# A change to a kernel

A Trainium2 kernel in raw Bass. Each change is traced through the code before it is run; then its result is given, and at the end why.

## The kernel

This version passes the check below. Parts that the changes do not touch are left out, as marked.

~~~python
import concourse.bass as bass
from concourse import mybir
from contextlib import ExitStack
BATCHES, SEQ, D = 16, 256, 256
HEADS, DK = 16, 16
EXPERTS, INNER = 8, 1024
P = 128
TOKENS = BATCHES * SEQ
HC = D // P
QT = SEQ // P
SLOT = 32
GROUPS = HEADS * SLOT // P
# ... lines 13 to 23 left out
COMB = D
TOKCOL = D + EXPERTS
# ... lines 26 to 30 left out
WCOLS = 3 * HC * INNER
# ... lines 32 to 39 left out
def build_program(nc, x, ctxT, wq, wk, wv, wo, bq, bk, bv, bo, confT, conf_b, wealth, g_attn, g_ffn,
                  gate_T, up_T, down_T, ident, tri, expert_row, expert_no, token_no, ones_at, pick_rows, pad_rows, out):
    disp = nc.dram_tensor("dispatched", [EXPERTS * REGION, ROW], fp32, kind="Internal").ap()
    with ExitStack() as keep:
        def sb(stack, name, shape, dt=fp32):
            return stack.enter_context(nc.sbuf_tensor(name, shape, dt))
# ... lines 46 to 60 left out
        *attention, attention_over = attention_stage(nc, sb, sem, load_third, stage, disp, out, x, ctxT, wq, wk, wv, wo,
# ... lines 62 to 66 left out
        def _(sp):
            attention[0](sp)
            experts[0](sp)
# ... lines 70 to 85 left out
class Alone:
    def __init__(self, eng, name, seen):
        self.eng, self.seen, self.register = eng, seen, eng.alloc_register(name)
    def wait_ge(self, semaphore, value):
        if not isinstance(value, int):
            self.eng.reg_mov(self.register, value)
            value = self.register
        self.eng.wait_ge(*self.seen)
        self.eng.wait_ge(semaphore, value)
def attention_stage(nc, sb_in, sem, load_third, stage, disp, out, x, ctxT, wq, wk, wv, wo,
                    bq, bk, bv, bo, confT, conf_b, wealth, g_attn, g_ffn, ident, tri,
                    expert_row, expert_no, token_no, ones_at, pick_rows, pad_rows, idn, pads, s_padded, counts, tiles):
    with ExitStack() as own:
        def sb(name, shape, dt=fp32):
            return sb_in(own, name, shape, dt)
        x_all = sb("x_all", [P, BATCHES, QT, D])
        cT = [sb(f"ctxT{i}", [P, HC, SEQ]) for i in range(2)]
        wq_s = sb("wq_s", [P, HC, D])
# ... lines 104 to 109 stand in the diff
        bo_s = sb("bo_s", [P, D])
        conf_s = sb("conf_s", [P, HC, EXPERTS])
        cb_s = sb("cb_s", [P, QT, EXPERTS])
        wealth_s = sb("wealth_s", [P, QT, EXPERTS])
        eoff = sb("eoff", [P, QT, EXPERTS])
        eno = sb("eno", [P, QT, EXPERTS])
        tok = sb("tok", [P, BATCHES * QT], i32)
        tri_s = sb("tri_s", [P, P])
        before = sb("before", [P, P], f32r)
        ones = sb("ones", [P, P], f32r)
        gates = sb("gates", [P, 2])
        tg = sb("tg", [P, 2])
        minus_half = sb("minus_half", [P, QT])
        stats = sb("stats", [P, QT, 6])
# ... lines 124 to 130 left out
        xn = sb("xn", [P, QT, D])
        xT = sb("xT", [P, HC, SEQ])
        dense = {what: sb(f"{what}_dense", [P, HC, SEQ]) for what in "QK"}
        high = {what: sb(f"{what}_high", [P, HC, SEQ], f32r) for what in "QK"}
        rest = {what: sb(f"{what}_rest", [P, HC, SEQ], f32r) for what in "QK"}
        q = [sb(f"queries{i}", [P, HPAIRS, SEQ], f32r) for i in range(2)]
        k = [sb(f"keys{i}", [P, HPAIRS, SEQ], f32r) for i in range(2)]
        picks = {what: sb(f"picks_{what}", [P, QT, P], f32r) for what in ("Q high", "Q rest", "K high", "K rest")}
        ones_row = sb("ones_row", [P, 1])
        max_neg = sb("max_neg", [P, QT, HEADS])
        max_rows = sb("max_rows", [HEADS, SEQ], f32r)
        v = [sb(f"values{i}", [P, QT, HEADS, SLOT]) for i in range(2)]
        probs = [sb(f"probs{i}", [P, HPG, QT, SEQ]) for i in range(2)]
        oS = sb("oS", [P, GROUPS, SEQ])
        rsum = sb("rsum", [P, QT, HEADS])
        on = sb("on", [P, QT, D])
        oT = sb("oT", [P, HC, SEQ])
        row = [sb(f"row{i}", [P, QT, ROW]) for i in range(2)]
        x2T = sb("x2T", [P, HC, SEQ])
# ... lines 150 to 154 left out
        bqs = sb("bqs", [P, HC])
# ... lines 156 to 163 left out
        ed = sb("ed", [P, QT])
        w1 = sb("w1", [P, QT])
        s8 = sb("s8", [P, QT, EXPERTS])
        sum2 = sb("sum2", [P, QT])
        c8 = sb("c8", [P, QT, EXPERTS])
        w2 = sb("w2", [P, QT])
        posf = sb("posf", [P, 2, QT])
        posi = sb("posi", [P, 2, QT], i32)
        scores = own.enter_context(nc.psum_tensor("scores", [P, HPP * QT, SEQ], fp32))
        maxps = own.enter_context(nc.psum_tensor("maxps", [P, 2, QT, SEQ], fp32))
        pv = own.enter_context(nc.psum_tensor("pv", [P, 512], fp32))
        misc = own.enter_context(nc.psum_tensor("misc", [P, MISC, 2, 256], fp32))
        names = """x_loaded x_rest_loaded ctx_loaded consts_loaded pads_loaded pads_stored consts_made constants_ready
            misc_written ln_stats ln_chain ln_scaled ln_done ln2_chain ln2_stats ln2_scaled
# ... lines 178 to 184 stand in the diff
        BACK = ["TO0", "TO1", "TN", "WO", "TX2", "LG"]
        FULL = ["V", "TO0", "TO1", "K", "TX", "TN", "WO", "RK", "Q", "TX2", "MT", "LG"]
        class Use:
            def __init__(self, order, before, rounds=None):
                self.order, self.before = order, before
                self.phase, self.rounds = (before % MISC, before // MISC) if rounds is None else (0, rounds)
            def place(self, what):
                n = self.phase + self.order.index(what)
                return n % MISC, self.rounds + n // MISC
            def bank(self, what):
                return misc[:, self.place(what)[0]]
            def freed(self, what):
                return misc_read[self.place(what)[0]]
            def free(self, eng, what):
                n, uses = self.place(what)
                if not (isinstance(uses, int) and uses == 0):
                    eng.wait_ge(misc_read[n], uses)
            def written(self, eng, what):
                eng.wait_ge(s["misc_written"], self.before + (self.order.index(what) + 1))
# ... lines 204 to 208 left out
        def units_before(b):
            last = isinstance(b, int) and b == BATCHES - 1
            return b * len(UNITS) + (2 * len(STACKS) if not last else len(STACKS))
        def unit(b, what):
            order = [n for n in UNITS if n not in STACKS] if isinstance(b, int) and b >= BATCHES - 2 else UNITS
            return units_before(b) + order.index(what)
        def has_two_homes(b):
            return isinstance(b, int) and b == BATCHES - 1
# ... lines 217 to 224 left out
        PRO0 = Use(["TX", "K", "Q"], 0)
        PRO1 = Use(["V", "TX", "K", "Q", "MT"], after_all(PRO0))
# ... lines 227 to 235 left out
        ITER14 = Use(without(AHEAD), after_all(full_use(BATCHES - 3)))
# ... lines 237 to 239 left out
        def over_batches(eng, body):
            body(0, 0, ITER0, True, True, False, False)
            body(1, 1, ITER1, True, True, True, False)
            with eng.Fori(1, BATCHES // 2 - 1) as i:
                for b, par in ((i * 2, 0), (i * 2 + 1, 1)):
                    body(b, par, full_use(b), True, True, True, True)
            body(BATCHES - 2, 0, ITER14, False, True, True, True)
            body(BATCHES - 1, 1, ITER15, False, False, True, True)
        def of_batch(b, t):
            return x_all[:, bass.ds(b, 1), t, :].rearrange("p o d -> p (o d)")
        def is_first(b):
            return isinstance(b, int) and b == 0
# ... lines 252 to 260 left out
        def attention_over(eng):
            eng.wait_ge(s["counted"], 1)
            eng.wait_ge(s["second_ready"], BATCHES + 1)
            eng.wait_ge(s["scattered"], BATCHES * 16 * 2 * QT)
            eng.wait_ge(s["x2_stored"], 16 * BATCHES)
# ... lines 266 to 272 left out
        def sync_attention(sp):
            def load_x(b, loaded="x_loaded"):
                sp.dma_start(x_all[:, b], x[b].rearrange("(t p) d -> p t d", p=P)).then_inc(s[loaded], 16)
            def load(of_all, name):
                for to, of in of_all:
                    sp.dma_start(to, of).then_inc(s[name], 16)
            def load_ctx(b, par):
                if not is_first(b):
                    sp.wait_ge(s["ctx_loaded"], b * 16)
                sp.dma_start(cT[par][:], ctxT[bass.ds(b, 1)].rearrange("o (c p) s -> p (o c) s", p=P)).then_inc(s["ctx_loaded"], 16)
            load_x(0)
            first = ((idn[:], ident), (wk_s[:], wk.rearrange("(c p) n -> p c n", p=P)), (bk_s[:], bk),
# ... lines 285 to 287 left out
            load_ctx(0, 0)
            load(first[1:], "first_loaded")
            load(((probs[0][:, :, 0, :], pick_rows),), "picks_loaded")
            load_ctx(1, 1)
            sp.wait_ge(s["x_loaded"], 16)
            load_x(1)
            consts = ((wv_s[:], wv.rearrange("(c p) n -> p c n", p=P)), (bv_s[:], bv),
# ... lines 295 to 299 left out
            assert len(consts) == NCONST
            load(consts, "consts_loaded")
            load(((pads[:], pad_rows),), "pads_loaded")
            def store_shift(b, par, use):
                use.read(sp, "MT")
                for u in range(HPP):
                    row_ = u * STACK + SHIFT
                    sp.dma_start(q[par][row_:row_ + 1].bitcast(fp32), max_rows[u * HPAIRS:(u + 1) * HPAIRS].bitcast(fp32)).then_inc(s["shifted"], 16)
            for b in range(2, BATCHES):
                load_x(b, "x_rest_loaded")
            store_shift(0, 0, PRO1)
            sp.wait_ge(s["pads_loaded"], 16)
            sp.dma_start(out[TOKENS:], pads[:, 0:D]).then_inc(s["pads_stored"], 16)
            def store_residual(b, use):
                use.read(sp, "WO")
# ... lines 315 to 323 stand in the diff
                    store_shift(b + 1, 1 - par, use)
            over_batches(sp, body)
            store_residual(BATCHES - 1, EPILOGUE)
            pad_experts(sp, range(0, EXPERTS, 2))
            sp.wait_ge(s["x2_stored"], 16 * BATCHES)
            sp.wait_ge(s["pads_stored"], 16)
        def tensor_attention(pe):
            mm = nc.tensor.matmul
            def turn(source, what, use):
                use.free(pe, what)
                for t in range(QT):
                    for c in range(HC):
                        last = nc.tensor.transpose(use.bank(what)[:, c, t * P:(t + 1) * P], source[:, t, c * P:(c + 1) * P], idn[:])
                last.then_inc(s["misc_written"], 1)
# ... lines 338 to 340 left out
            def project(weights, source, what, use):
                use.free(pe, what)
                for o in range(HC):
                    for c in range(HC):
                        last = mm(use.bank(what)[:, o, :], weights[:, c, o * P:(o + 1) * P], source[:, c, :], start=c == 0, stop=c == HC - 1)
                last.then_inc(s["misc_written"], 1)
            def project_q(use):
                use.read(pe, "TX")
                project(wq_s, xT, "Q", use)
            def project_k(b, par, use):
                pe.wait_ge(s["ctx_loaded"], b * 16 + 16)
                project(wk_s, cT[par], "K", use)
            def project_v(par, use):
                use.free(pe, "V")
# ... lines 355 to 360 stand in the diff
                    pe.wait_ge(s["unit_read"], n)
            def stack(b, what, c, n):
                if c == 0:
                    pe.wait_ge(s["q_split" if what == "Q" else "k_split"], b + 1)
                write_unit(n)
                for i in range(QT):
                    for part, source in (("high", high), ("rest", rest)):
                        for half in range(HPP):
                            r = slice(half * STACK, (half + 1) * STACK)
                            last = mm(scores[:, half * QT + i, :], picks[f"{what} {part}"][r, i, :], source[what][r, c, :],
                                      start=part == "high", stop=part == "rest")
                last.then_inc(s["unit_written"], 1)
            def max_scores(b, par, pair, units):
                if pair == 0:
                    pe.wait_ge(s["unit_read"], units)
                if not (is_first(b) and pair == 0):
                    pe.wait_ge(s["max_taken"], b * HPAIRS + pair)
                for t in range(QT):
                    for u in range(HPP):
                        r = slice(u * STACK, u * STACK + SHIFT)
                        last = mm(maxps[:, u, t, :], q[par][r, pair, t * P:(t + 1) * P], k[par][r, pair, :], start=True, stop=True)
                last.then_inc(s["max_scored"], 1)
            def turn_maxima(b, use):
                pe.wait_ge(s["max_taken"], b * HPAIRS + HPAIRS)
                use.free(pe, "MT")
                for t in range(QT):
                    last = nc.tensor.transpose(use.bank("MT")[0:HEADS, 0, t * P:(t + 1) * P], max_neg[:, t, :], idn[:])
                last.then_inc(s["misc_written"], 1)
            def score(b, par, pair):
                if pair == 0:
                    pe.wait_ge(s["shifted"], b * (16 * HPP) + 16 * HPP)
                if has_two_homes(b) and pair > 0:
                    if pair == 1:
                        pe.wait_ge(s["max_taken"], BATCHES * HPAIRS)
# ... lines 395 to 398 left out
                for t in range(QT):
                    for u in range(HPP):
                        r = slice(u * STACK, (u + 1) * STACK)
                        last = mm(to[:, u * QT + t, :], k[par][r, pair, t * P:(t + 1) * P], q[par][r, pair, :],
                                  start=True, stop=True)
                last.then_inc(s["unit_written"], 1)
            def weigh(b, par, g):
                pe.wait_ge(s["unit_read"], unit(b, f"S{2 * g + 1}") + 1)
                if not (is_first(b) and g == 0):
                    pe.wait_ge(s["pv_read"], b * GROUPS + g)
                for t in range(QT):
                    for j in range(HPG):
                        last = mm(pv[j * SLOT:(j + 1) * SLOT, 0:SEQ], v[par][:, t, g * HPG + j, :], probs[g % 2][:, j, t, :],
                                  start=t == 0, stop=t == QT - 1)
                last.then_inc(s["pv_done"], 1)
            def turn_heads(b, t, use):
                if t == 0:
                    pe.wait_ge(s["pv_read"], b * GROUPS + GROUPS)
                use.free(pe, f"TO{t}")
                for g in range(GROUPS):
                    last = nc.tensor.transpose(use.bank(f"TO{t}")[:, g // 2, (g % 2) * P:(g % 2 + 1) * P], oS[:, g, t * P:(t + 1) * P], idn[:])
                last.then_inc(s["misc_written"], 1)
# ... lines 421 to 423 left out
            def attn_out(use):
                use.read(pe, "TN")
                use.free(pe, "WO")
                for t in range(QT):
                    for c in range(HC):
                        last = mm(use.bank("WO")[:, t, :], oT[:, c, t * P:(t + 1) * P], wo_s[:, c, :], start=c == 0, stop=c == HC - 1)
                last.then_inc(s["misc_written"], 1)
# ... lines 431 to 433 left out
            def logits(use):
                use.read(pe, "TX2")
                use.free(pe, "LG")
                for t in range(QT):
                    for c in range(HC):
                        last = mm(use.bank("LG")[:, t, 0:EXPERTS], x2T[:, c, t * P:(t + 1) * P], conf_s[:, c, :], start=c == 0, stop=c == HC - 1)
                last.then_inc(s["misc_written"], 1)
            def ranks(b, use):
                pe.wait_ge(s["masks_ready"], b + 1)
                use.free(pe, "RK")
                for t in range(QT):
                    mm(use.bank("RK")[:, t, 0:EXPERTS], before[:], m12[:, t, :], start=True, stop=False)
                    if t == 1:
                        mm(use.bank("RK")[:, t, 0:EXPERTS], ones[:], m12[:, 0, :], start=False, stop=False)
                    last = mm(use.bank("RK")[:, t, 0:EXPERTS], ones[:], macc[:], start=False, stop=True)
                last.then_inc(s["misc_written"], 1)
# ... lines 450 to 461 left out
            turn_x(1, PRO1)
            max_scores(0, 0, 0, len(STACKS))
            project_k(1, 1, PRO1)
            max_scores(0, 0, 1, len(STACKS))
            project_q(PRO1)
            for pair in range(2, HPAIRS):
                max_scores(0, 0, pair, len(STACKS))
                if pair < 6:
                    stack_first(1, STACKS[pair - 2])
            turn_maxima(0, PRO1)
            def body(b, par, use, ahead, nxt, back, late):
                def max_of_next(pair):
                    if nxt:
                        max_scores(b + 1, 1 - par, pair, units_before(b))
# ... lines 476 to 483 stand in the diff
                score(b, par, 0)
# ... lines 485 to 492 stand in the diff
                    turn_x(b + 2, use)
                if back:
                    turn_normed(use)
                score(b, par, 2)
                weigh(b, par, 0)
                score(b, par, 3)
                max_of_next(3)
                if back:
                    attn_out(use)
                score(b, par, 4)
                max_of_next(4)
                if late:
                    ranks(b - 2, use)
                stack_ahead("K0")
                weigh(b, par, 1)
                score(b, par, 5)
                if ahead:
                    project_q(use)
                max_of_next(5)
                score(b, par, 6)
                weigh(b, par, 2)
                max_of_next(6)
                score(b, par, 7)
                if back:
                    turn_x2(b - 1, 1 - par, use)
                max_of_next(7)
                stack_ahead("K1")
                weigh(b, par, 3)
                if nxt:
                    turn_maxima(b + 1, use)
                stack_ahead("Q0")
# ... lines 524 to 529 stand in the diff
            turn_heads(last_batch, 1, EPILOGUE)
            turn_normed(EPILOGUE)
            attn_out(EPILOGUE)
            ranks(last_batch - 1, EPILOGUE)
            turn_x2(last_batch, last_batch % 2, EPILOGUE)
            logits(EPILOGUE)
            ranks(last_batch, EPILOGUE2)
            pe.wait_ge(s["rows_ready"], BATCHES)
            EPILOGUE2.free(pe, "COUNT")
            mm(EPILOGUE2.bank("COUNT")[:, 0, 0:EXPERTS], ones[:], macc[:], start=True, stop=True).then_inc(s["misc_written"], 1)
        def scalar_attention(act):
            def exps(b, pair):
                act.wait_ge(s["unit_written"], unit(b, f"S{pair}") + 1)
                g = pair // 2
                if not (is_first(b) and g < 2):
# ... lines 545 to 558 left out
            def norm_x2(b, par):
                act.wait_ge(s["ln2_scaled"], b + 1)
                if not (isinstance(b, int) and b < 2):
                    act.wait_ge(s["scattered"], (b - 1) * (16 * 2 * QT))
                for t in range(QT):
                    nc.scalar.activation(row[par][:, t, 0:D], of_batch(b, t), ACT.Identity, bias=shift2[:, t:t + 1],
                                         scale=rstd2[:, t:t + 1]).then_inc(s["ln2_done"], 1)
            def read_whole(to, what, use):
                use.written(act, what)
                nc.scalar.activation(to, use.bank(what)[:], ACT.Copy).then_inc(use.freed(what), 1)
            def read_dense(b, what, bias, scale, use):
                use.written(act, what)
                if not is_first(b):
                    act.wait_ge(s["q_split" if what == "Q" else "k_split"], b)
                for c in range(HC):
                    last = nc.scalar.activation(dense[what][:, c, :], use.bank(what)[:, c, :], ACT.Identity, bias=bias[:, c:c + 1], scale=scale)
# ... lines 575 to 577 left out
            def read_k(b, use):
                read_dense(b, "K", bk_s, 1.0, use)
            def read_pv(b, g):
                act.wait_ge(s["pv_done"], b * GROUPS + (g + 1))
                nc.scalar.activation(oS[:, g, :], pv[:, 0:SEQ], ACT.Copy).then_inc(s["pv_read"], 1)
# ... lines 583 to 588 left out
            def high_part(b, what, use):
                use.read(act, what)
                if not is_first(b):
                    act.wait_ge(s["unit_written"], first_stack_unit(b - 1, what + "1") + 1)
                nc.scalar.activation(high[what][:], dense[what][:], ACT.Copy).then_inc(s["high_chain"], 1)
# ... lines 594 to 596 left out
            for b, use in ((0, PRO0), (1, PRO1)):
# ... lines 598 to 600 left out
                high_part(b, "K", use)
# ... lines 602 to 608 left out
            def body(b, par, use, ahead, nxt, back, late):
                def stack_ahead(what):
                    if ahead:
                        read_stack(par, what[0], int(what[1]), unit(b, what))
                if ahead:
# ... lines 614 to 616 left out
                if ahead:
# ... lines 618 to 630 left out
                if ahead:
# ... lines 632 to 647 left out
            second_weight(BATCHES - 2)
            norm_x2(BATCHES - 1, (BATCHES - 1) % 2)
            read_whole(x2T[:], "TX2", EPILOGUE)
            sigmoid(EPILOGUE)
            second_weight(BATCHES - 1)
            nc.scalar.activation(ez[:], z[:], ACT.Silu).then_inc(s["second_ready"], 1)
            pad_experts(act, range(1, EXPERTS, 2))
        def vector_attention(dve):
            V = nc.vector
            alone = Alone(dve, "dve_awaited", (s["x_loaded"], 16))
# ... lines 658 to 660 left out
            def stats_x(b):
                if isinstance(b, int) and b < 2:
                    dve.wait_ge(s["x_loaded"], b * 16 + 16)
                else:
                    dve.wait_ge(s["x_rest_loaded"], 16 * (BATCHES - 2))
                if not is_first(b):
                    alone.wait_ge(s["ln_stats"], b)
                link = chain(alone, "ln_chain", QT, b)
                for t in range(QT):
                    link(V.bn_stats(stats[:, t, :], of_batch(b, t)))
                if not is_first(b):
                    alone.wait_ge(s["ln_done"], b * QT)
# ... lines 673 to 675 left out
            def norm_heads(b, t, use):
                use.written(dve, f"TO{t}")
                heads = use.bank(f"TO{t}")[:].rearrange("p a (h c) -> p (a h) c", c=SLOT)
                V.reciprocal(rsum[:, t, :], heads[:, :, DK]).then_inc(s["sums_inverted"], 1)
                dve.wait_ge(s["sums_inverted"], b * QT + (t + 1))
                V.tensor_tensor(on[:, t, :].rearrange("p (h d) -> p h d", d=DK), heads[:, :, 0:DK],
                                rsum[:, t, :].unsqueeze(2).to_broadcast([P, HEADS, DK]), ALU.mult).then_inc(use.freed(f"TO{t}"), 1)
            def residual(b, use):
                use.written(dve, "WO")
                dve.wait_ge(s["bias_added"], b + 1)
                if not is_first(b):
                    dve.wait_ge(s["ln2_done"], b * QT)
                xb = x_all[:, bass.ds(b, 1)].rearrange("p o t d -> p (o t d)")
                V.scalar_tensor_tensor(xb, use.bank("WO")[:].rearrange("p t d -> p (t d)"), tg[:, 0:1], xb,
                                       ALU.mult, ALU.add).then_inc(use.freed("WO"), 1)
                use.read(alone, "WO")
                link = chain(alone, "ln2_chain", QT, b)
                for t in range(QT):
                    link(V.bn_stats(stats2[:, t, :], of_batch(b, t)))
# ... lines 695 to 700 stand in the diff
                    last = V.tensor_tensor(v[par][:, t, :, 0:DK], use.bank("V")[:, t, :].rearrange("p (h d) -> p h d", d=DK),
                                           bv_s[:].rearrange("p (h d) -> p h d", d=DK), ALU.add)
                last.then_inc(use.freed("V"), 1)
            def maxima(b, pair):
                dve.wait_ge(s["max_scored"], b * HPAIRS + (pair + 1))
                to = max_neg[:].rearrange("p t (u n) -> p u t n", u=HPP)[:, :, :, pair]
                V.tensor_reduce(to, maxps[:], AX.X, ALU.max, negate=True).then_inc(s["max_taken"], 1)
            def read_maxima(b, use):
                use.written(dve, "MT")
                if not is_first(b):
                    dve.wait_ge(s["shifted"], b * (16 * HPP))
                V.tensor_copy(max_rows[:], use.bank("MT")[0:HEADS, 0, :]).then_inc(use.freed("MT"), 1)
            def read_logits(b, use):
                use.written(dve, "LG")
                V.tensor_tensor(z[:], use.bank("LG")[:, :, 0:EXPERTS], cb_s[:], ALU.add).then_inc(use.freed("LG"), 1)
# ... lines 716 to 726 left out
            def second_choice(b):
# ... lines 728 to 730 left out
                V.tensor_tensor(dv[:], v2[:], v1[:], ALU.subtract)
# ... lines 732 to 736 left out
            def positions(b, par, use):
                use.written(dve, "RK")
                if not is_first(b):
                    dve.wait_ge(s["scattered"], b * (16 * 2 * QT))
                V.tensor_tensor(u8[:], use.bank("RK")[:, :, 0:EXPERTS], eoff[:], ALU.add).then_inc(use.freed("RK"), 1)
# ... lines 742 to 761 left out
            def rest_part(b, what):
                dve.wait_ge(s["high_chain"], b * 2 + (1 if what == "K" else 2))
                V.tensor_tensor(rest[what][:], dense[what][:], high[what][:].bitcast(fp32),
                                ALU.subtract).then_inc(s["q_split" if what == "Q" else "k_split"], 1)
            stats_x(0)
            dve.wait_ge(s["picks_loaded"], 16)
            for n, what in enumerate("QK"):
                for m, part in enumerate(("high", "rest")):
# ... lines 770 to 773 left out
            V.memset(v[1][:], 1.0)
            V.memset(macc[:].bitcast(fp32), 0.0)
            rest_part(0, "K")
            for rows in row:
                V.memset(rows[:, :, D:], 0.0)
            rest_part(0, "Q")
            V.memset(ones[:].bitcast(fp32), 1.0).then_inc(s["constants_ready"], 1)
            dve.wait_ge(s["constants_ready"], 1)
            dve.wait_ge(s["consts_loaded"], 16 * NCONST)
            dve.wait_ge(s["consts_made"], 2)
            V.tensor_copy(before[:], tri_s[:])
            read_v(0, PRO1)
            for pair in range(HPAIRS):
                maxima(0, pair)
                if pair == 1:
# ... lines 789 to 794 stand in the diff
                    if nxt:
                        maxima(b + 1, pair)
                if ahead:
                    stats_x(b + 2)
                if nxt:
                    read_v(1 - par, use)
                max_of_next(0)
                if back:
                    norm_heads(b - 1, 0, use)
                max_of_next(1)
                if back:
                    norm_heads(b - 1, 1, use)
                max_of_next(2)
                if late:
                    first_choice(b - 2)
# ... lines 810 to 820 left out
                if nxt:
# ... lines 822 to 825 left out
            b = BATCHES - 1
# ... lines 827 to 836 left out
            EPILOGUE2.written(dve, "COUNT")
            link = chain(dve, "count_chain", 2, 0)
            link(V.tensor_copy(counts[:], EPILOGUE2.bank("COUNT")[:, 0, 0:EXPERTS]))
            link(V.tensor_scalar(tiles[:], EPILOGUE2.bank("COUNT")[:, 0, 0:EXPERTS], float(TILE - 1 - FIRST), None, ALU.add))
            V.tensor_single_scalar(tiles[:], tiles[:], TILE.bit_length() - 1, ALU.arith_shift_right).then_inc(s["counted"], 1)
            dve.wait_ge(s["counted"], 1)
        def gpsimd_attention(pool):
            G = nc.gpsimd
            alone = Alone(pool, "pool_awaited", (s["half_made"], 1))
            def scale_of(b, name, stats_ready, mv_, rstd_, shift_, done):
                alone.wait_ge(s[stats_ready], b + 1)
                link = chain(alone, name, 3, b)
                link(G.tensor_scalar(rstd_[:], mv_[:, :, 1], EPS, None, ALU.add))
                link(G.tensor_tensor(rstd_[:], rstd_[:], minus_half[:], ALU.pow))
                link(G.tensor_tensor(shift_[:], mv_[:, :, 0], rstd_[:], ALU.mult))
                G.tensor_scalar(shift_[:], shift_[:], -1.0, None, ALU.mult).then_inc(s[done], 1)
            def scale_x(b):
                scale_of(b, "scale_chain", "ln_stats", mv, rstd, shift, "ln_scaled")
            def add_bias(b):
# ... lines 856 to 861 stand in the diff
                    alone.wait_ge(s["unit_written"], units)
                G.tensor_copy(high[what][:], dense[what][:]).then_inc(s["high_chain"], 1)
                alone.wait_ge(s["high_chain"], b * 2 + (1 if what == "K" else 2))
                G.tensor_tensor(rest[what][:], dense[what][:], high[what][:].bitcast(fp32),
                                ALU.subtract).then_inc(s["q_split" if what == "Q" else "k_split"], 1)
            def scatter(b, par):
                alone.wait_ge(s["rows_ready"], b + 1)
                for t in range(QT):
                    for c in range(2):
                        pool.indirect_dma_start(disp, bass.IndirectOffsetOnAxis(posi[:, c, t:t + 1], axis=0),
                                                row[par][:, t, :], None).then_inc(s["scattered"], 16)
            G.memset(minus_half[:], -0.5).then_inc(s["half_made"], 1)
            pool.wait_ge(s["half_made"], 1)
            scale_x(0)
            scale_x(1)
            pool.wait_ge(s["first_loaded"], 16 * NFIRST)
            pool.wait_ge(s["ctx_loaded"], 32)
# ... lines 879 to 881 left out
            pool.wait_ge(s["consts_made"], 2)
            G.tensor_scalar(bo_s[:], bo_s[:], tg[:, 0:1], None, ALU.mult).then_inc(s["values_made"], 1)
            pool.wait_ge(s["values_made"], 1)
            add_bias(0)
            add_bias(1)
            def body(b, par, use, ahead, nxt, back, late):
                if ahead:
                    scale_x(b + 2)
                    split(b + 2, "K", use, units_before(b) + (UNITS.index("K1") + 1 - len(UNITS)))
                if back:
                    scale_of(b - 1, "scale2_chain", "ln2_stats", mv2, rstd2, shift2, "ln2_scaled")
                if ahead:
                    split(b + 2, "Q", use, units_before(b))
                if late:
# ... lines 896 to 901 stand in the diff
            scatter(BATCHES - 1, (BATCHES - 1) % 2)
        return sync_attention, tensor_attention, scalar_attention, vector_attention, gpsimd_attention, attention_over
def expert_stage(nc, sb_in, sem, load_third, disp, out, idn, tiles, stage, s_stage, s_hi, s_split, s_padded, attention_over):
    with ExitStack() as own:
        def sb(name, shape, dt=fp32):
            return sb_in(own, name, shape, dt)
        stages = [stage] + [sb(f"stage{i}", [P, WCOLS]) for i in range(1, STAGES)]
        split = sb("w_split", [P, 2, WCOLS], f32r)
        hi, lo = split[:, 0, :], split[:, 1, :]
        xg = sb("xg", [P, TT, ROW])
        x_hi = sb("x_hi", [P, HC, TILE], f32r)
        x_lo = sb("x_lo", [P, HC, TILE], f32r)
        x_full = sb("x_full", [P, HC, FIRST])
        silu = [sb(f"silu{i}", [P, 2, TILE]) for i in range(2)]
# ... lines 916 to 921 left out
        y = sb("y", [P, TT, D])
        y_rest = sb("y_rest", [P, TT, D])
# ... lines 924 to 926 left out
        turned = own.enter_context(nc.psum_tensor("turned", [P, HC, TILE], fp32))
# ... lines 928 to 954 left out
        def weights(of, mat):
            return of[:, mat * third:(mat + 1) * third].rearrange("p (c n) -> p c n", c=IC if mat == 2 else HC)
        def wait_stage(eng, e, n):
            eng.wait_ge(s_stage[e % STAGES][n], 16 * (e // STAGES + 1))
        def over_tiles(eng, name, first, rest, before_rest=None):
            r = eng.alloc_register(name)
            eng.reg_mov(r, 0)
            for e in range(EXPERTS):
# ... lines 963 to 965 left out
                with eng.If(count > 0):
                    if before_rest:
                        before_rest(e)
                    with eng.Fori(0, count) as j:
                        done = eng.snap(r)
                        rest(e, j, done, done + (e + 1))
                        eng.reg_add(r, r, 1)
            return eng.snap(r)
        def over_tiles_hinted(eng, name, first, rest, before_rest):
# ... lines 975 to 977 left out
            for e in range(EXPERTS):
# ... lines 979 to 985 left out
                with nc.body(body, valid_engines=[eng.engine]):
                    before_rest(e)
                    with eng.Fori(0, count) as j:
                        done = eng.snap(r)
                        rest(e, j, done, done + (e + 1))
# ... lines 991 to 993 left out
        def is_zero(n):
            return isinstance(n, int) and n == 0
        def sync_experts(sp):
            def load_rows(first_row):
                sp.dma_start(xg[:], disp[bass.ds(first_row, TILE)].rearrange("(t p) d -> p t d", p=P)).then_inc(s_rows, 16)
            def first(e, r, n):
                if not is_zero(n):
                    sp.wait_ge(s_noted, n)
                if e < 2:
                    sp.wait_ge(s_padded[e], 16 if e == 0 else 16 * (EXPERTS - 1))
                load_rows(e * REGION)
            def rest(e, j, r, n):
                sp.wait_ge(s_noted, n)
                load_rows(j * TILE + (e * REGION + FIRST))
            attention_over(sp)
            done = over_tiles(sp, "sp_count", first, rest)
            sp.wait_ge(s_noted, done + EXPERTS)
            load_rows(0)
        def tensor_experts(pe):
            mm = nc.tensor.matmul
            def turn_rows(after_load):
                pe.wait_ge(s_rows, after_load)
                for t in range(TT):
                    for c in range(HC):
                        last = nc.tensor.transpose(turned[:, c, t * P:(t + 1) * P], xg[:, t, c * P:(c + 1) * P], idn[:])
                last.then_inc(s_turned, 1)
            def gate_up(pair, n):
                pe.wait_ge(s_made, n * PAIRS + (pair + 1))
                for mat, bank in ((0, gate[pair % 2]), (1, up[pair % 2])):
                    for i in range(2):
                        cols = slice((2 * pair + i) * P, (2 * pair + i + 1) * P)
                        terms = [(w, r, c) for w, r in ((hi, x_hi), (hi, x_lo), (lo, x_hi)) for c in range(HC)]
                        for m, (w, r, c) in enumerate(terms):
                            last = mm(bank[:, i, :], weights(w, mat)[:, c, cols], r[:, c, :],
                                      start=m == 0, stop=m == len(terms) - 1)
                last.then_inc(s_pair, 1)
            def contract(pair, r_before, n):
# ... lines 1031 to 1033 left out
                for i in (2 * pair, 2 * pair + 1):
                    for t in range(TT):
                        rows, cols = slice(t * P, (t + 1) * P), slice(2 * third + i * D, 2 * third + (i + 1) * D)
                        mm(down[t][:].rearrange("p (n d) -> p n d", n=2), h_hi[:, i, rows], split[:, :, cols],
                           start=i == 0, stop=False, skip_group_check=True)
                        last = mm(down[t][:, 0:D], h_lo[:, i, rows], hi[:, cols],
# ... lines 1040 to 1042 left out
            def rest(e, j, r, n):
# ... lines 1044 to 1056 left out
            def first_gate_up(e, half, n):
                pe.wait_ge(s_made, n * PAIRS + (half + 1))
                w = stages[e % STAGES]
                for mat, bank in ((0, gate[half]), (1, up[half])):
                    if half == 0:
                        wait_stage(pe, e, mat)
                    for c in range(HC):
                        last = mm(bank[:].rearrange("p a b -> p (a b)"), x_full[:, c, :],
                                  weights(w, mat)[:, c, half * (INNER // 2):(half + 1) * (INNER // 2)],
                                  start=c == 0, stop=c == HC - 1)
# ... lines 1067 to 1074 left out
            def first_contract(e, half, pieces):
                pe.wait_ge(s_flipped, 2 * e + half + 1)
                w = weights(stages[e % STAGES], 2)
                for i in pieces:
                    at = half * (IC // 2) + i
                    last = mm(down[0][:, 0:D], hT[half][:, i, :], w[:, at, :], start=at == 0, stop=at == IC - 1)
# ... lines 1081 to 1095 left out
            over_tiles_hinted(pe, "pe_count", first, rest, before_rest)
        def scalar_experts(act):
# ... lines 1098 to 1101 left out
            def rest(e, j, r, n):
# ... lines 1103 to 1130 left out
            over_tiles(act, "act_count", first, rest)
        def vector_experts(dve):
            V = nc.vector
            def rest_of_rows(done):
                dve.wait_ge(s_xhi, done)
                V.tensor_tensor(x_lo[:], turned[:], x_hi[:].bitcast(fp32), ALU.subtract).then_inc(s_xlo, 1)
# ... lines 1137 to 1150 left out
            def rest(e, j, r, n):
                note_rows(e)
                dve.wait_ge(s_flipped, 2 * e + 2)
                for pair in range(PAIRS):
# ... lines 1155 to 1157 left out
                    V.tensor_tensor(h_lo[:, 2 * pair:2 * pair + 2, :], h[pair % 2][:],
                                    h_hi[:, 2 * pair:2 * pair + 2, :].bitcast(fp32), ALU.subtract).then_inc(s_hlo, 1)
                next_rows(r, n, e + 1)
                for t in range(TT):
                    V.tensor_scalar(y_rest[:, t, :], down[t][:, D:2 * D], weight[:, t:t + 1], None, ALU.mult).then_inc(s_y_rest, 1)
                for t in range(TT):
                    dve.wait_ge(s_y_rest, r * TT + (t + 1))
                    V.scalar_tensor_tensor(y[:, t, :], down[t][:, 0:D], weight[:, t:t + 1], y_rest[:, t, :],
                                           ALU.mult, ALU.add).then_inc(s_y, 1)
            def first(e, r, n):
                def rest_of_weights(*halves):
                    for m, half in halves:
                        dve.wait_ge(s_hi, len(HALVES) * e + HALVES.index((m, half)) + 1)
                        V.tensor_tensor(lo[:, part(m, half)], stages[e % STAGES][:, part(m, half)],
                                        hi[:, part(m, half)].bitcast(fp32), ALU.subtract).then_inc(s_split[m], 1)
# ... lines 1173 to 1184 left out
                V.tensor_scalar(y[:, 0, :], down[0][:, 0:D], weight[:, 0:1], None, ALU.mult).then_inc(s_y, TT)
# ... lines 1186 to 1188 left out
            over_tiles(dve, "dve_count", first, rest)
        def gpsimd_experts(pool):
            alone = Alone(pool, "pool_awaited2", (s_stage[0][0], 16))
            def wait_added(firsts, r, t=0):
                alone.wait_ge(s_added, r * (16 * TT) + 16 * (t + 1))
# ... lines 1194 to 1201 left out
            def first(e, r, n):
                if 0 < e and e + STAGES - 1 < EXPERTS:
                    alone.wait_ge(s_down, n)
# ... lines 1205 to 1212 left out
            def rest(e, j, r, n):
# ... lines 1214 to 1218 left out
            done = over_tiles(pool, "pool_count", first, rest)
            wait_added(EXPERTS, done)
        return sync_experts, tensor_experts, scalar_experts, vector_experts, gpsimd_experts
def kernel(x, ctx_1024, g_xattn, g_ffn, L0_xattn_w_q, L0_xattn_b_q, L0_xattn_w_k, L0_xattn_b_k,
           L0_xattn_w_v, L0_xattn_b_v, L0_xattn_w_o, L0_xattn_b_o, L0_ffn_conf_w, L0_ffn_conf_b,
           L0_ffn_gate_w, L0_ffn_up_w, L0_ffn_down_w, L0_ffn_wealth):
    import numpy as np
    import concourse.bacc as bacc
    from concourse.bass_utils import run_bass_kernel_spmd
    def a(value):
        return np.asarray(value)
    blocks = P // DK
    heads = [blocks * c + i for c in range(HC) for i in range(blocks)]
    def head_columns(w):
        return np.ascontiguousarray(w.reshape(HEADS, DK, D)[heads].reshape(D, D).T)
    def head_rows(b):
        return np.ascontiguousarray(b.reshape(HEADS, DK)[heads].reshape(HC, P).T)
    def on_partitions(row, repeat=1):
        return np.ascontiguousarray(np.broadcast_to(np.tile(row.reshape(-1), repeat), (P, row.size * repeat)))
    def by_partition(w):
        e, rows, cols = w.shape
        return np.ascontiguousarray(w.transpose(0, 2, 1).reshape(e, cols // P, P, rows).transpose(0, 2, 1, 3).reshape(e, P, -1))
    pad_rows = np.zeros((P, ROW), np.float32)
    pad_rows[:, TOKCOL] = np.arange(TOKENS, TOKENS + P, dtype=np.int32).view(np.float32)
    pick_rows = np.zeros((P, 2, 2, QT, P), np.float32)
    for n, terms in enumerate((((0, 2), (1,)), ((0, 1), (2,)))):
        for part in range(2):
            for i in range(BLOCKS):
                for u in range(HPP):
                    for term in terms[part]:
                        for dim in range(DK):
                            pick_rows[DK * (HPP * i + u) + dim, n, part, i % QT, STACK * u + DK * term + dim] = 1
    ones_at = np.zeros((P, 1), np.float32)
    ones_at[SHIFT::STACK] = 1
# ... lines 1253 to 1259 stand in the diff
        "wo": np.ascontiguousarray(a(L0_xattn_w_o).T),
        "bq": head_rows(a(L0_xattn_b_q)),
        "bk": head_rows(a(L0_xattn_b_k)),
        "bv": on_partitions(a(L0_xattn_b_v)),
        "bo": on_partitions(a(L0_xattn_b_o)),
        "confT": np.ascontiguousarray(a(L0_ffn_conf_w).T),
        "conf_b": on_partitions(a(L0_ffn_conf_b), QT),
        "wealth": on_partitions(a(L0_ffn_wealth), QT),
        "g_attn": on_partitions(a(g_xattn)),
        "g_ffn": on_partitions(a(g_ffn)),
        "gate_T": by_partition(a(L0_ffn_gate_w)),
        "up_T": by_partition(a(L0_ffn_up_w)),
        "down_T": by_partition(a(L0_ffn_down_w)),
        "ident": np.eye(P, dtype=np.float32),
        "tri": np.triu(np.ones((P, P), np.float32), 1),
        "expert_row": on_partitions(experts * REGION, QT),
        "expert_no": on_partitions(experts, QT),
        "token_no": np.ascontiguousarray(np.arange(TOKENS, dtype=np.int32).reshape(-1, P).T),
        "ones_at": ones_at,
        "pick_rows": pick_rows.reshape(P, HPG, SEQ),
# ... lines 1280 to 1284 left out
    out = nc.dram_tensor("out", [TOKENS + P, D], fp32, kind="ExternalOutput").ap()
    build_program(nc, out=out, **handles)
    result = run_bass_kernel_spmd(nc, [arrays], core_ids=[0])
    return result.results[0]["out"][:TOKENS].reshape(BATCHES, SEQ, D)
~~~

## The check

Each version is built for the chip and then run in the instruction-level simulator with its race detector on. The run must end, and the outputs must be finite and agree with the reference within bounds. A version can fail by a data race, a semaphore race, a deadlock, NaN or inf, wrong values, a read of memory that it has not written, or a refusal by the build. The simulator fills memory that was never written with NaN and refuses most reads of bytes that still belong to an earlier tile.

## Change 1, to the kernel above

~~~diff
--- before.py
+++ after.py
@@ -104,6 +104,10 @@
         wk_s = sb("wk_s", [P, HC, D])
         wv_s = sb("wv_s", [P, HC, D])
         wo_s = sb("wo_s", [P, HC, D])
+        w_high = {what: sb(f"w{what}_high", [P, HC, D], f32r) for what in "kv"}
+        w_rest = {what: sb(f"w{what}_rest", [P, HC, D], f32r) for what in "kv"}
+        c_high = [sb(f"ctx_high{i}", [P, HC, SEQ], f32r) for i in range(2)]
+        c_rest = [sb(f"ctx_rest{i}", [P, HC, SEQ], f32r) for i in range(2)]
         bq_s = sb("bq_s", [P, HC])
         bk_s = sb("bk_s", [P, HC])
         bv_s = sb("bv_s", [P, D])
@@ -178,7 +182,7 @@
             ln2_done bias_added q_split k_split high_chain unit_written unit_read first_loaded picks_loaded picks_ready half_made shifted max_scored max_taken pv_done pv_read
             sums_inverted x2_stored sigmoid_half_ready route_chain masks_ready second_ready
             rows_chain rows_ready scattered count_chain counted values_made
-            scale_chain scale2_chain""".split()
+            scale_chain scale2_chain ctx_high_made ctx_split w_high_made w_split""".split()
         s = {n: sem(n) for n in names}
         misc_read = [sem(f"misc_read{n}") for n in range(MISC)]
         AHEAD, NEXT, LATE = ["K", "TX", "Q"], ["V", "MT"], ["RK"]
@@ -315,9 +319,15 @@
                 sp.dma_start(out[bass.ds(b * SEQ, SEQ)].rearrange("(t p) d -> p t d", p=P),
                              x_all[:, bass.ds(b, 1)].rearrange("p o t d -> p (o t) d")).then_inc(s["x2_stored"], 16)
             def body(b, par, use, ahead, nxt, back, late):
-                if ahead:
+                if isinstance(b, int) and ahead:
                     sp.wait_ge(s["misc_written"], use.before)
                     load_ctx(b + 2, par)
+                    if b == 1:
+                        use.written(sp, "V")
+                        load_ctx(b + 3, 1 - par)
+                elif ahead:
+                    sp.wait_ge(s["ctx_split"], b - 1)
+                    load_ctx(b + 3, 1 - par)
                 if back:
                     store_residual(b - 1, use)
                 if nxt:
@@ -355,6 +365,23 @@
                 for t in range(QT):
                     for c in range(HC):
                         last = mm(use.bank("V")[:, t, :], cT[par][:, c, t * P:(t + 1) * P], wv_s[:, c, :], start=c == 0, stop=c == HC - 1)
+                last.then_inc(s["misc_written"], 1)
+            def three_terms(high, rest, high2, rest2):
+                return [(l, r, c) for l, r in ((high, high2), (high, rest2), (rest, high2)) for c in range(HC)]
+            def project_k_in_parts(b, par, use):
+                pe.wait_ge(s["ctx_split"], b - 2)
+                use.free(pe, "K")
+                terms = three_terms(w_high["k"], w_rest["k"], c_high[par], c_rest[par])
+                for o in range(HC):
+                    for n, (l, r, c) in enumerate(terms):
+                        last = mm(use.bank("K")[:, o, :], l[:, c, o * P:(o + 1) * P], r[:, c, :], start=n == 0, stop=n == len(terms) - 1)
+                last.then_inc(s["misc_written"], 1)
+            def project_v_in_parts(par, use):
+                use.free(pe, "V")
+                terms = three_terms(c_high[par], c_rest[par], w_high["v"], w_rest["v"])
+                for t in range(QT):
+                    for n, (l, r, c) in enumerate(terms):
+                        last = mm(use.bank("V")[:, t, :], l[:, c, t * P:(t + 1) * P], r[:, c, :], start=n == 0, stop=n == len(terms) - 1)
                 last.then_inc(s["misc_written"], 1)
             def write_unit(n):
                 if not (isinstance(n, int) and n == 0):
@@ -476,8 +503,10 @@
                 def stack_ahead(what):
                     if ahead:
                         stack(b + 2, what[0], int(what[1]), unit(b, what))
-                if nxt:
+                if isinstance(b, int) and b < 2:
                     project_v(1 - par, use)
+                elif nxt:
+                    project_v_in_parts(1 - par, use)
                 max_of_next(0)
                 if back:
                     turn_heads(b - 1, 0, use)
@@ -485,8 +514,10 @@
                 if back:
                     turn_heads(b - 1, 1, use)
                 max_of_next(1)
-                if ahead:
+                if isinstance(b, int) and ahead:
                     project_k(b + 2, par, use)
+                elif ahead:
+                    project_k_in_parts(b + 2, par, use)
                 score(b, par, 1)
                 max_of_next(2)
                 if ahead:
@@ -524,6 +555,7 @@
                 if back:
                     logits(use)
                 stack_ahead("Q1")
+            pe.wait_ge(s["w_split"], 2)
             over_batches(pe, body)
             last_batch = BATCHES - 1
             turn_heads(last_batch, 0, EPILOGUE)
@@ -695,6 +727,10 @@
                 for t in range(QT):
                     last = V.bn_aggr(mv2[:, t, :], stats2[:, t, :])
                 last.then_inc(s["ln2_stats"], 1)
+            def split_weights(n, what, raw):
+                V.tensor_copy(w_high[what][:], raw[:]).then_inc(s["w_high_made"], 1)
+                dve.wait_ge(s["w_high_made"], n + 1)
+                V.tensor_tensor(w_rest[what][:], raw[:], w_high[what][:].bitcast(fp32), ALU.subtract).then_inc(s["w_split"], 1)
             def read_v(par, use):
                 use.written(dve, "V")
                 for t in range(QT):
@@ -789,6 +825,8 @@
                     rest_part(1, "K")
                 if pair == 2:
                     rest_part(1, "Q")
+                if pair >= 6:
+                    split_weights(pair - 6, "kv"[pair - 6], (wk_s, wv_s)[pair - 6])
             read_maxima(0, PRO1)
             def body(b, par, use, ahead, nxt, back, late):
                 def max_of_next(pair):
@@ -856,6 +894,12 @@
                 pool.wait_ge(s["ln_done"], b * QT + QT)
                 xb = x_all[:, bass.ds(b, 1)].rearrange("p o t d -> p (o t) d")
                 G.tensor_tensor(xb, xb, bo_s[:].unsqueeze(1).to_broadcast([P, QT, D]), ALU.add).then_inc(s["bias_added"], 1)
+            def split_ctx(c, par, use):
+                alone.wait_ge(s["ctx_loaded"], c * 16 + 16)
+                use.written(alone, "V")
+                G.tensor_copy(c_high[par][:], cT[par][:]).then_inc(s["ctx_high_made"], 1)
+                alone.wait_ge(s["ctx_high_made"], c - 2)
+                G.tensor_tensor(c_rest[par][:], cT[par][:], c_high[par][:].bitcast(fp32), ALU.subtract).then_inc(s["ctx_split"], 1)
             def split(b, what, use, units):
                 use.read(alone, what)
                 if not is_first(b):
@@ -896,6 +940,10 @@
                     scatter(b - 2, par)
                 if ahead:
                     add_bias(b + 2)
+                if isinstance(b, int) and b == 1:
+                    split_ctx(3, 1, use)
+                if ahead and not is_first(b):
+                    split_ctx(b + 3, 1 - par, use)
             over_batches(pool, body)
             scale_of(BATCHES - 1, "scale2_chain", "ln2_stats", mv2, rstd2, shift2, "ln2_scaled")
             scatter(BATCHES - 2, BATCHES % 2)
@@ -1253,7 +1301,7 @@
     experts = np.arange(EXPERTS, dtype=np.float32)
     arrays = {
         "x": a(x),
-        "ctxT": np.ascontiguousarray(a(ctx_1024).transpose(0, 2, 1)),
+        "ctxT": np.ascontiguousarray(a(ctx_1024)[[*range(BATCHES), BATCHES - 1]].transpose(0, 2, 1)),
         "wq": head_columns(a(L0_xattn_w_q)),
         "wk": head_columns(a(L0_xattn_w_k)),
         "wv": np.ascontiguousarray(a(L0_xattn_w_v).T),
~~~

### Trace

1. Hunks in order.
- Buffers: `w_high`, `w_rest` for k and v, and `c_high`, `c_rest` as pairs. That is eight f32r tiles of [P, 2, 256].
- Names: `ctx_high_made`, `ctx_split`, `w_high_made`, `w_split`.
- SP body: ctx loads for static b stay at b+2, with an extra b+3 load at b == 1. In the loop it waits `ctx_split` and loads b+3.
- PE: `project_k_in_parts`, `project_v_in_parts`, used from b = 2 on. `pe.wait_ge(s["w_split"], 2)` stands before the batches.
- DVE: `split_weights` at pairs 6 and 7 of the prologue.
- Pool: `split_ctx` at the end of bodies from b = 1 on.
- Host: `ctxT` gains a 17th batch, a copy of the last.

2. Space. Each new tile takes 2 * 256 * 4 = 2048 bytes, so eight take 16 KiB. The large printed parts: x_all 32, q and k 32, probs 16, values 8, stage 24, cT 4, weights 8, dense/high/rest 12, picks 4, oS 4, and roughly 25 for the rest. That gives near 170 KiB. With 16 more it stays well under the roughly 208 KiB the Trainium skill's SBUF page calls usable.

3. DRAM index. The loop gives b = 2..13, so the last load is `load_ctx(16, 0)`. The host list `[*range(BATCHES), BATCHES - 1]` has 17 entries, indices 0..16. The handle's shape comes from left-out lines. Nothing printed contradicts it.

4. Are SP's loads into `cT` safe against earlier readers?
- b=0: ctx 2 into cT[0], after `misc_written` at ITER0.before, as in the old code.
- b=1: ctx 3 into cT[1] after all ITER0 writes. V(1) read cT[1] in body 0, so it is free. Then `use.written(sp, "V")` covers V(2) from cT[0], and K(2) came earlier in PE order. ctx 4 may then overwrite cT[0].
- b=2: `ctx_split >= 1` means ctx 3 is split. ctx 5 goes into cT[1]. K(3) read cT[1] raw in body 1. The pool reaches its split of ctx 3 only after `split(3, "K")`, whose `use.read` needs the K bank read, hence written. Covered.
- b=13: `ctx_split >= 12`, so ctx 3..14 are split, and ctx 16 replaces ctx 14. Covered.

5. Can `ctx_loaded` be met by mixed increments? Each `load_ctx(n)` waits `n * 16` before issuing, so only one load is in flight. PE's wait for K(3) at 64 is met by ctx 0..3 only, since ctx 4 is issued only after SP saw 64. The DMA page's warning about two DMAs sharing a semaphore is answered by that wait.

6. Pool's split, counts. `split_ctx(3)`: `ctx_high_made` must reach 1; `split_ctx(4)`: 2; `split_ctx(16)`: 14. Each equals the number of copies made. The wait between copy and subtract also satisfies the GPSIMD same-engine rule. Operands are SBUF only, which is legal for Pool.

7. Does `split_ctx` overwrite `c_high` still being read? At body b it writes ctx b+3 over ctx b+1. Readers of b+1 are K(b+1), in body b-1, and V(b+1), in body b. `use.written(alone, "V")` in body b waits for V(b+1), and PE completes matmuls in order. For b=13, ctx 16 over ctx 14 follows V(14). The overwrite direction is sound.

8. Weights. `split_weights(0, "k")` and `(1, "v")` bring `w_split` to 2, with `w_high_made` waits 1 and 2 between copy and subtract. PE waits 2 before any body. The wv read follows `consts_loaded`. The wk_s load is in `first`; DVE reads it after `rest_part(0, "K")`, whose `high_chain` follows a K projection, whose own load wait lies in left-out lines. The rounded f32r writes feed f32r matmuls, both operands f32r.

9. Accumulation. Six terms per region, `start` at n == 0 and `stop` at the last. Regions o or t run one after another in one bank, each finished before the next starts. A later start clears bits only, and the finished group is not added to again. Dropping rest*rest loses very little.

10. Who orders `split_ctx` before PE reads? First K. `project_k_in_parts(B)` waits `ctx_split >= B - 2`: K(4) in body 2 waits 2, meaning ctx 3 and 4. K(15) in body 13 waits 13. Right.

11. Now V. `project_v_in_parts` has only `use.free(pe, "V")`, with no `ctx_split` wait. Middle trip: body 7 reads ctx 8. K(8) in body 6 already waited `ctx_split >= 6`, ctx 3..8, so it holds by PE's own order. Body 14 reads ctx 15, covered by K(15). First trip: body 2 reads `c_high[1]`, `c_rest[1]` of ctx 3. K(3) was in body 1, and there `isinstance(b, int) and ahead` chose the raw `project_k`, which waits `ctx_loaded` but not `ctx_split`. K(4), the first wait on `ctx_split` in PE, stands after V(3) in body 2.

12. Does another chain order V(3) after `split_ctx(3)`? Pool's body 1: scale_x(3), split K, scale_of(0), split Q, add_bias(3), then `split_ctx(3, 1, use)` and `split_ctx(4, 0, use)`. PE's last waits in body 1 that reach Pool are `k_split` and `q_split` at 4 in `stack`, both raised before `split_ctx(3)`. `bias_added` for batch 3 is awaited only by `residual(3)`. `use.free(pe, "V")` waits for the read of a bank last used near the end of ITER1, by ACT or DVE. Those readers depend at most on `ln2_scaled` of batch 0, also earlier in Pool. SP's wait on `ctx_split` is in body 2, and PE's first use of `shifted` there comes after V(3), with the value from body 1. In the printed lines only SP and K wait on `ctx_split`. The chain is absent.

13. Consequence. In time, Pool's two small operations probably finish before PE gets through the remaining scores of body 1, so the values would likely be right. The ordering is nevertheless missing: Pool's write of `c_high[1]` and `c_rest[1]` against PE's read for V(3).

14. Hang check. SP body b needs splits made in Pool body b-2. Pool body b needs the load at the start of SP body b and V of that body, PE's first item. PE's K(b+2) needs Pool body b-1. No cycle appears.

15. Weighing. Space, indices, counts, overwrites and deadlock all close. What remains is V(3) in the first loop trip, reading parts that nothing orders after the Pool writes. A race detector should report it as a data race. The forecast is B, with some doubt for left-out lines that might add an indirect order.

Verdict before the run: it fails with a data race (chance of passing: 19 in 100).

### Result

The version failed with a data race.

~~~text
RaceCondition: Single-core race (core 0)
READ(ctx_high1) without proper synchronization with prior op WRITE(ctx_high1) which is Pool instruction #43, but this READ is only synchronized with Pool instructions through #41.
Prior Instruction I-7924 :  PL TensorCopy wait:S[misc_written]>=14 out=[dt.float32r@ctx_high1_set:[[512, 128], [1, 512]]] in=[dt.float32@ctxT1_set:[[512, 128], [1, 512]]]  update:S[ctx_high_made]++1
Current Instruction I-1189 :  PE Matmult wait:S[misc_read0]>=R[PE_tmp_1186] out=[dt.float32@misc_set:[[1536, 128], [1, 256]]] in=[dt.float32r@wv_high_set:[[512, 128], [1, 256]], dt.float32r@ctx_high1_set:[[512, 128], [1, 128]]] start_tensor_calc=True stop_tensor_calc=False tile_size=(128, 128) tile_position=(0, 0) 
~~~

## Trying a fix

Steps 11 and 12 found it: the PE read of `ctx_high1`, beside `wv_high`, is V(3) in body 2, ordered only through Pool #41, while the copy is #43. V needs its own `ctx_split` wait, counted like K's; that covers `c_rest` too.

~~~diff
--- before.py
+++ after.py
@@ -377,5 +377,6 @@
                         last = mm(use.bank("K")[:, o, :], l[:, c, o * P:(o + 1) * P], r[:, c, :], start=n == 0, stop=n == len(terms) - 1)
                 last.then_inc(s["misc_written"], 1)
-            def project_v_in_parts(par, use):
+            def project_v_in_parts(b, par, use):
+                pe.wait_ge(s["ctx_split"], b - 2)
                 use.free(pe, "V")
                 terms = three_terms(c_high[par], c_rest[par], w_high["v"], w_rest["v"])
@@ -507,5 +508,5 @@
                     project_v(1 - par, use)
                 elif nxt:
-                    project_v_in_parts(1 - par, use)
+                    project_v_in_parts(b + 1, 1 - par, use)
                 max_of_next(0)
                 if back:
~~~

V(3) now waits for `ctx_split` 1, raised by the subtract that follows the copy; V(15) waits for 13 of the 14 increments. From body 3 on, K of the same batch has already waited for that count. Pool splits ctx 3 needing only V(2), so no cycle arises. The risks are one more register-valued wait on PE and a fault that this race hid; both seem small. Chance of passing: 86 in 100.

The patched version passed the check.

The pass confirms the cause: the patch cures the fault by putting V(3) after Pool's copy and subtract. From body 3 on the wait repeats K's. It gives up no part of the change; it was not run on a chip. A `ctx_split` wait for 1 at the end of PE's body 1 would likely serve too. "needing only V(2)" is false: `split_ctx` also waits `ctx_loaded`, behind Pool's earlier waits.

## Why change 1 failed

The rule is in the Trainium skill's architecture page: engines run independently, and only semaphores order them.

Before the change V read the raw `cT`. PE had already waited in `project_k` for `ctx_loaded` of the same batch, and that wait covered V. The raw K(3) still takes that wait, but it says nothing of Pool's split.

On a chip a late Pool would give PE unwritten or half-written parts, so harm is possible. Pool may usually finish first (not run).

The trace in hindsight. The verdict before the run was right. Steps 11 and 12 decided it, and the message confirms that no indirect chain orders the read.

Step 14 has one slip: "SP body b needs splits made in Pool body b-2". For b = 2, `ctx_split >= 1` needs ctx 3, split in Pool body 1, which is b-1. From b = 3 on, ctx b+1 is split in body b-2. Its finding of no cycle stands.

Step 2's "roughly 25 for the rest" was an estimate, and step 3 left the handle's shape to left-out lines. Part of steps 8 and 12 also leaned on left-out lines. The patched version, with the same tiles and host list, settles space, index and hang for the simulator. Step 13's timing remark remains untested.

To carry over. When a steady-state consumer relies on a wait made one iteration earlier by another consumer of the same data, check the first iteration after the special-cased ones, where that earlier consumer may still take the old path without the wait.
